# A change to a kernel

A Trainium2 kernel in Tile for eight cores. Each change is traced through the code before it is run; then its result is given, and at the end why.

## The inputs

From the reference program:

~~~python
kernel_name = 'mk_flamingo_gated_d2_seqx_r4_644b22'
~~~

The reference program's inputs, by name, type and shape, before any split over the cores:

~~~text
x: bfloat16 [8, 256, 256]
ctx_1024: bfloat16 [8, 77, 256]
g_xattn: bfloat16 [2]
g_ffn: bfloat16 [2]
L0_xattn_Wq: bfloat16 [256, 256]
L0_xattn_Wkv: bfloat16 [512, 256]
L0_xattn_Wout: bfloat16 [256, 256]
L0_xattn_bout: bfloat16 [256]
L0_ffn_w1: bfloat16 [8, 256, 704]
L0_ffn_w3: bfloat16 [8, 256, 704]
L0_ffn_w2: bfloat16 [8, 704, 256]
L1_xattn_W_q: bfloat16 [256, 256]
L1_xattn_b_q: bfloat16 [256]
L1_xattn_W_k: bfloat16 [256, 256]
L1_xattn_b_k: bfloat16 [256]
L1_xattn_W_v: bfloat16 [256, 256]
L1_xattn_b_v: bfloat16 [256]
L1_xattn_W_o: bfloat16 [256, 256]
L1_xattn_b_o: bfloat16 [256]
L1_ffn_ln_g: bfloat16 [256]
L1_ffn_ln_b: bfloat16 [256]
L1_ffn_Wr: bfloat16 [256, 7]
L1_ffn_W1: bfloat16 [7, 256, 1024]
L1_ffn_W3: bfloat16 [7, 256, 1024]
L1_ffn_W2: bfloat16 [7, 1024, 256]
L1_ffn_W1s: bfloat16 [256, 1024]
L1_ffn_W3s: bfloat16 [256, 1024]
L1_ffn_W2s: bfloat16 [1024, 256]
~~~

## The kernel

This version passes the check below.

~~~python
import numpy as np
import ml_dtypes
import concourse.bass as bass
import concourse.tile as tile
from concourse import mybir
BF = mybir.dt.bfloat16
F16 = mybir.dt.float16
F32 = mybir.dt.float32
ACT = mybir.ActivationFunctionType
ALU = mybir.AluOpType
AX = mybir.AxisListType
GROUPS = [list(range(8))]
EPS = 1e-5
CAP = 732
def input_shard_spec():
    c8 = ("core_a", "core_b", "hbm")
    return {
        "x": (None, c8, None),
        "ctx_1024": (c8, None, None),
        "L0_ffn_w1": (c8, None, None),
        "L0_ffn_w3": (c8, None, None),
        "L0_ffn_w2": (c8, None, None),
    }
def _consts():
    p = np.arange(128)
    ident = np.eye(128)
    blk = p // 32
    same = (blk[:, None] == blk[None, :]).astype(np.float64)
    tri = same * (p[:, None] < p[None, :])
    trif = (p[:, None] < p[None, :]).astype(np.float64)
    iota = np.tile(np.arange(1, 129), (128, 1))
    bs = np.zeros((128, 16))
    wl = np.zeros((128, 4, 128))
    for j in range(2):
        bs[p, 8 * j + 4 * j + p // 32] = 1.0
        for b in range(8):
            wl[b, 2 * j] = b < 4 * j + p // 32
            wl[b, 2 * j + 1] = b == 4 * j + p // 32
    i8 = np.tile(np.arange(8), (128, 1))
    cb = np.concatenate([ident, tri, trif, iota, bs, wl.reshape(128, 512), i8], axis=1).astype(ml_dtypes.bfloat16)
    cf = np.zeros((128, 204), np.float32)
    for q in range(2):
        cf[:, q] = ((p // 16) % 2 == q)
        cf[:, 2 + q] = ((p // 32) % 2 == q)
    cf[:, 4] = -0.5
    cf[:, 5] = -0.5
    for g in range(4):
        cf[:, 6 + g] = (p // 32 == g)
    cf[:, 12:140] = np.eye(128)
    cf[p, 140 + (p // 64) * 32 + p % 32] = 1.0
    return cb, cf
def kernel(tc, ins, outs):
    nc = tc.nc
    out = outs[0]
    V, S, T, G, SY = nc.vector, nc.scalar, nc.tensor, nc.gpsimd, nc.sync
    cb_np, cf_np = _consts()
    cb_d = nc.inline_tensor(cb_np, name="cb_tab")
    cf_d = nc.inline_tensor(cf_np, name="cf_tab")
    ids_d = nc.inline_tensor(np.arange(8, dtype=np.float32), name="ids_tab")
    with tc.sbuf_pool(name="sb", bufs=1) as sb, tc.psum_pool(name="ps", bufs=1) as pp:
        def st(shape, dt, name, bufs=1, tag=None):
            return sb.tile(shape, dt, name=name, tag=tag or name, bufs=bufs)
        def pa(name):
            return pp.tile([128, 2, 512], F32, name=name, tag="A", bufs=2)
        NB = {"b": 2, "av": 2}
        def pb(name, dt=F32, tag="b"):
            return pp.tile([128, 512] if dt == F32 else [128, 1024], dt, name=name, tag=tag, bufs=NB[tag])
        cb = st([128, 1048], BF, "cb")
        cf = st([128, 204], F32, "cf")
        xb = st([128, 2, 256], BF, "xb")
        ctx = st([77, 256], BF, "ctx")
        Wn = {}
        def ldw(name, rows, eng=SY):
            t = st([128, rows // 128, 256], BF, "ld_" + name)
            eng.dma_start(out=t[:], in_=ins[name].rearrange("(n p) d -> p n d", p=128))
            Wn[name] = t
        warm = st([1, 2], F32, "warm")
        V.memset(warm[:], 0.0)
        mhalf = st([128, 1], F32, "mhalf")
        G.memset(mhalf[:], -0.5)
        SY.dma_start(out=xb[:, 0, :], in_=ins["x"][0:4].rearrange("b s d -> (b s) d"))
        S.dma_start(out=ctx[:], in_=ins["ctx_1024"][0])
        SY.dma_start(out=cb[:, 0:128], in_=cb_d[:, 0:128])
        ldw("L0_xattn_Wkv", 512, S)
        S.activation(warm[:, 1:2], warm[:, 0:1], ACT.Exp)
        SY.dma_start(out=xb[:, 1, :], in_=ins["x"][4:8].rearrange("b s d -> (b s) d"))
        ldw("L0_xattn_Wq", 256)
        SY.dma_start(out=cf[:], in_=cf_d[:, :])
        for nm in ("L1_xattn_W_k", "L1_xattn_W_v"):
            ldw(nm, 256)
        bqk = st([1, 512], BF, "bqk")
        SY.dma_start(out=bqk[:, 0:256], in_=ins["L1_xattn_b_q"][:].unsqueeze(0))
        SY.dma_start(out=bqk[:, 256:512], in_=ins["L1_xattn_b_k"][:].unsqueeze(0))
        gt = st([128, 4], BF, "gt")
        SY.dma_start(out=gt[:, 0:2], in_=ins["g_xattn"][:].unsqueeze(0).to_broadcast([128, 2]))
        SY.dma_start(out=gt[:, 2:4], in_=ins["g_ffn"][:].unsqueeze(0).to_broadcast([128, 2]))
        bob = st([128, 2, 256], BF, "bob")
        SY.dma_start(out=bob[:, 0, :], in_=ins["L0_xattn_bout"][:].unsqueeze(0).to_broadcast([128, 256]))
        SY.dma_start(out=bob[:, 1, :], in_=ins["L1_xattn_b_o"][:].unsqueeze(0).to_broadcast([128, 256]))
        ldw("L0_xattn_Wout", 256)
        for nm in ("L1_xattn_W_q", "L1_xattn_W_o"):
            ldw(nm, 256)
        bcol = st([128, 4], BF, "bcol")
        with nc.allow_non_contiguous_dma(reason="bias columns"):
            for i, nm in enumerate(("L1_ffn_ln_g", "L1_ffn_ln_b")):
                SY.dma_start(out=bcol[:, 2 * i:2 * i + 2], in_=ins[nm].rearrange("(h p) -> p h", p=128))
            bvc = st([128, 2], BF, "bvc")
            SY.dma_start(out=bvc[:], in_=ins["L1_xattn_b_v"].rearrange("(h p) -> p h", p=128))
            wr = st([128, 2, 7], BF, "wr")
            SY.dma_start(out=wr[:], in_=ins["L1_ffn_Wr"].rearrange("(k p) e -> p k e", p=128))
        SY.dma_start(out=cb[:, 128:1048], in_=cb_d[:, 128:1048])
        w1 = st([128, 2, 768], BF, "w1")
        w3 = st([128, 2, 768], BF, "w3")
        G.memset(w1[:, :, 704:768], 0.0)
        G.memset(w3[:, :, 704:768], 0.0)
        w2 = st([128, 6, 256], BF, "w2")
        SY.dma_start(out=w1[:, :, 0:704], in_=ins["L0_ffn_w1"][0].rearrange("(k p) f -> p k f", p=128))
        SY.dma_start(out=w3[:, :, 0:704], in_=ins["L0_ffn_w3"][0].rearrange("(k p) f -> p k f", p=128))
        SY.dma_start(out=w2[:, 0:5, :], in_=ins["L0_ffn_w2"][0, 0:640, :].rearrange("(n p) d -> p n d", p=128))
        SY.dma_start(out=w2[0:64, 5, :], in_=ins["L0_ffn_w2"][0, 640:704, :])
        pid = nc.sync.partition_id()
        eix = st([128, 1], F32, "eix")
        SY.dma_start(out=eix[:], in_=ids_d[bass.ds(pid, 1)].unsqueeze(0).to_broadcast([128, 1]))
        def load_expert(w1d, w3d, w2d):
            a = st([128, 2, 1024], BF, "We1", bufs=5)
            b = st([128, 2, 1024], BF, "We3", bufs=5)
            c = st([128, 8, 256], BF, "We2", bufs=5)
            SY.dma_start(out=a[:], in_=w1d.rearrange("(k p) f -> p k f", p=128))
            SY.dma_start(out=b[:], in_=w3d.rearrange("(k p) f -> p k f", p=128))
            SY.dma_start(out=c[:], in_=w2d.rearrange("(n p) d -> p n d", p=128))
            return a, b, c
        def load_routed(e):
            return load_expert(ins["L1_ffn_W1"][e], ins["L1_ffn_W3"][e], ins["L1_ffn_W2"][e])
        Wsh = load_expert(ins["L1_ffn_W1s"], ins["L1_ffn_W3s"], ins["L1_ffn_W2s"])
        We = [load_routed(e) for e in range(4)]
        ctxT = st([128, 2, 80], BF, "ctxT")
        onesr = st([1, 512], BF, "onesr")
        G.memset(onesr[:], 1.0)
        own = []
        for l in range(2):
            k_own = st([128, 2, 2, 80], BF, f"kown{l}")
            v_own = st([77, 2, 16, 17], BF, f"vown{l}")
            G.memset(v_own[:, 0, :, 16:17], 1.0)
            G.memset(v_own[:, 1, :, 16:17], 0.0)
            G.memset(k_own[:, :, :, 77:80], 0.0)
            own.append((k_own, v_own))
        Kt = [st([128, 8, 2, 2, 80], BF, f"K{l}") for l in range(2)]
        Vt = [st([77, 8, 2, 16, 17], BF, f"V{l}") for l in range(2)]
        iota, i8c = cb[:, 384:512], cb[:, 1040:1048]
        ident = cb[:, 0:128]
        identf = st([128, 128], F32, "identf")[:]
        V.tensor_copy(identf, ident)
        ident16 = st([128, 128], F16, "ident16")
        V.tensor_copy(ident16[:], ident)
        tg = st([128, 6], F32, "tg")
        S.activation(tg[:, 0:4], gt[:], ACT.Tanh)
        V.tensor_scalar(tg[:, 4:5], tg[:, 2:3], scalar1=0.5, scalar2=None, op0=ALU.mult)
        bcf = st([128, 4], F32, "bcf")
        sel = st([128, 64], BF, "sel")
        V.tensor_copy(sel[:], cf[:, 140:204])
        def wT(name):
            t = Wn[name]
            rows = t.shape[1] * 128
            o = st([128, 2, rows], BF, "T_" + name)
            for h in range(rows // 256):
                ps = pb("wt", BF)
                psv = ps[:].rearrange("p (k o) -> p k o", k=2)
                for k in range(2):
                    for oo in range(2):
                        T.transpose(psv[:, k, oo * 128:(oo + 1) * 128], t[:, 2 * h + oo, k * 128:(k + 1) * 128], ident)
                (V.tensor_copy if h == 0 else S.copy)(o[:, :, h * 256:(h + 1) * 256], psv[:, :, 0:256])
            return o
        def ctx_tr():
            ps = pb("ct", BF, "av")
            for k in range(2):
                T.transpose(ps[:, k * 80:k * 80 + 77], ctx[:, k * 128:(k + 1) * 128], cb[0:77, 0:77])
            V.tensor_copy(ctxT[:, :, 0:77], ps[:, 0:160].rearrange("p (k t) -> p k t", k=2)[:, :, 0:77])
        def make_k(l, WkT):
            ps = pb("kk", F32, "av")
            for half in range(2):
                o = ps[:, half * 80:half * 80 + 77]
                for k in range(2):
                    T.matmul(o, lhsT=WkT[:, k, half * 128:(half + 1) * 128],
                             rhs=ctxT[:, k, 0:77], start=(k == 0), stop=(k == 1 and l == 0))
                if l == 1:
                    T.matmul(o, lhsT=bqk[0:1, 256 + half * 128:256 + (half + 1) * 128], rhs=onesr[0:1, 0:77],
                             start=False, stop=True)
            pv = ps[:, 0:160].rearrange("p (h t) -> p h t", h=2)[:, :, 0:77]
            k_own = own[l][0]
            S.copy(k_own[:, 0, :, 0:77], pv)
            V.tensor_sub(k_own[:, 1, :, 0:77], pv, k_own[:, 0, :, 0:77])
        def make_v(l, WvT, voff):
            ps = pb("vv", F32, "av")
            for k in range(2):
                T.matmul(ps[0:77, 0:256], lhsT=ctxT[:, k, 0:77],
                         rhs=WvT[:, k, voff:voff + 256], start=(k == 0), stop=(k == 1))
            pv = ps[0:77, 0:256].rearrange("p (h d) -> p h d", h=16)
            v_own = own[l][1]
            S.copy(v_own[:, 0, :, 0:16], pv)
            V.tensor_sub(v_own[:, 1, :, 0:16], pv, v_own[:, 0, :, 0:16])
        def share_kv(l):
            with tc.collective(replica_groups=GROUPS, shared_outs=[Kt[l][:], Vt[l][:]], sems=2) as cc:
                a = cc.remote_dma_broadcast_einops(Kt[l][:].rearrange("p r q h t -> p r (q h t)"), own[l][0][:].rearrange("p q h t -> p (q h t)"),
                                                   remote_sem=cc.sems[0], repeat="R p c -> S p R c")
                b = cc.remote_dma_broadcast_einops(Vt[l][:].rearrange("p r q h d -> p r (q h d)"), own[l][1][:].rearrange("p q h d -> p (q h d)"),
                                                   remote_sem=cc.sems[1], repeat="R p c -> S p R c")
                cc.wait_inc(cc.sems[0], a, acquire=[Kt[l][:]])
                cc.wait_inc(cc.sems[1], b, acquire=[Vt[l][:]])
        def stats(xin, nm):
            bs = st([128, 6], F32, "bs", bufs=2)
            mv = st([128, 2], F32, "mv", bufs=2)
            V.bn_stats(bs[:], xin)
            V.bn_aggr(mv[:], bs[:])
            return mv
        def rstd(vap, e0=EPS, mul=1.0):
            r = st([128, 1], F32, "rs", bufs=2)
            if mul == 1.0:
                V.tensor_scalar(r[:], vap, scalar1=e0, scalar2=None, op0=ALU.add)
            else:
                V.tensor_scalar(r[:], vap, scalar1=mul, scalar2=e0, op0=ALU.mult, op1=ALU.add)
            G.tensor_tensor(r[:], r[:], mhalf[:], op=ALU.pow)
            return r
        def ln_n(xin, nm):
            mv = stats(xin, nm)
            r = rstd(mv[:, 1:2])
            xn = st([128, 256], F32, "xn", bufs=2)
            V.tensor_scalar(xn[:], xin, scalar1=mv[:, 0:1], scalar2=r[:], op0=ALU.subtract, op1=ALU.mult)
            return xn
        def tr_n(xn):
            xh = st([128, 2, 128], BF, "xh", bufs=2)
            xl = st([128, 2, 128], BF, "xl", bufs=2)
            ps = pb("xt")
            psv = ps[:, 0:256].rearrange("p (k t) -> p k t", k=2)
            for k in range(2):
                T.transpose(psv[:, k, :], xn[:, k * 128:(k + 1) * 128], identf)
            S.copy(xh[:], psv)
            V.tensor_sub(xl[:], psv, xh[:])
            return xh, xl
        def ln_t(xin, nm):
            return tr_n(ln_n(xin, nm))
        def qproj(l, j, xhl, WqT):
            qh = st([128, 2, 4, 2, 32], BF, "qh", bufs=2)
            ql = st([128, 2, 4, 2, 32], BF, "ql", bufs=2)
            psq = pb("q", F32, "av")
            for half in range(2):
                o = psq[:, half * 128:half * 128 + 128]
                for ti, xt in enumerate(xhl):
                    for k in range(2):
                        last = T.matmul(o, lhsT=WqT[:, k, half * 128:(half + 1) * 128], rhs=xt[:, k, :],
                                 start=(ti == 0 and k == 0), stop=(ti == 1 and k == 1 and l == 0))
                if l == 1:
                    last = T.matmul(o, lhsT=bqk[0:1, half * 128:(half + 1) * 128], rhs=onesr[0:1, 0:128], start=False, stop=True)
            ov = psq[:, 0:256].rearrange("p (h b s) -> p (h b) s", h=2, b=4)
            hv, lv = [t[:].rearrange("p h b a s -> p (h b) a s") for t in (qh, ql)]
            for par in range(2):
                S.activation(hv[:, :, par, :], ov, ACT.Copy, scale=cf[:, par:par + 1])
            for par in range(2):
                lst = V.scalar_tensor_tensor(lv[:, :, par, :], ov, cf[:, par:par + 1], hv[:, :, par, :],
                                       op0=ALU.mult, op1=ALU.subtract)
            return qh, ql, last, lst
        def S1(c):
            j, gg = c["j"], c["gg"]
            qh, ql = c["q"][0:2]
            Kx = c["K"]
            sc = c["sc"] = pa("sc")
            for half in range(2):
                for i2 in range(2):
                    o0 = (2 * i2 + half) * 77
                    for ti, (qq, kk) in enumerate(((qh, 0), (ql, 0), (qh, 1))):
                        for bb in range(2):
                            b = 2 * i2 + bb
                            for gl in range(2):
                                r0 = 32 * (2 * gg + gl)
                                T.matmul(sc[64 * bb:64 * bb + 64, gl, o0:o0 + 77],
                                         lhsT=qq[r0:r0 + 32, half, b, :, :].rearrange("p a s -> p (a s)"),
                                         rhs=Kx[r0:r0 + 32, 4 * j + b, kk, half, 0:77],
                                         start=(half == 0 and i2 == 0 and ti == 0), stop=(ti == 2),
                                         tile_position=(r0, 64 * bb), skip_group_check=True)
            scv = sc[:, :, 0:308].rearrange("p h (g k) -> p h g k", g=4)
            mx = st([128, 8], F32, "mx", bufs=2)
            V.tensor_reduce(mx[:].rearrange("p (h g) -> p h g", h=2), scv, axis=AX.X, op=ALU.max)
            sm = c["sm"] = st([128, 2, 4, 77], F32, "sm", bufs=2)
            V.tensor_tensor(sm[:], scv, mx[:].rearrange("p (h g) -> p h g", h=2).unsqueeze(3).to_broadcast([128, 2, 4, 77]), op=ALU.subtract)
        def S2(c):
            pr = c["pr"] = st([128, 8, 77], F16, "pr", bufs=2)
            c["exp"] = S.activation(pr[:].rearrange("p g k -> p (g k)"), c["sm"][:].rearrange("p h g k -> p (h g k)"), ACT.Exp, scale=0.25)
        def S3(c):
            pr = c["pr"]
            pt = pb("pt", F16)
            for pi in range(8):
                T.transpose(pt[0:77, pi * 128:(pi + 1) * 128], pr[:, pi, :], ident16[:])
            pts = c["pts"] = st([77, 8, 128], F16, "pts", bufs=2)
            ptv = pt[0:77, :].rearrange("p (g x) -> p g x", g=8)
            (S.copy if c["gg"] and not c["j"] else V.tensor_copy)(pts[:], ptv)
        def S4(c):
            j, gg, pts, Vx = c["j"], c["gg"], c["pts"], c["V"]
            av = pb("av", F32, "av")
            for i2 in range(2):
                for half in range(2):
                    for gl in range(2):
                        pi = 4 * half + 2 * gg + gl
                        a0 = ((i2 * 2 + half) * 2 + gl) * 34
                        for ti in range(2):
                            for bb in range(2):
                                T.matmul(av[64 * bb:64 * bb + 64, a0:a0 + 34], lhsT=pts[:, gl * 4 + i2 * 2 + half, 64 * bb:64 * bb + 64],
                                         rhs=Vx[:, 4 * j + 2 * i2 + bb, ti, 2 * pi:2 * pi + 2, :].rearrange("p a d -> p (a d)"),
                                         start=(ti == 0), stop=(ti == 1))
            avv = av[:, 0:272].rearrange("p (g a d) -> p g a d", g=8, a=2)
            ri = st([128, 8], F32, "ri", bufs=2)
            V.reciprocal(ri[:], avv[:, :, 0, 16])
            rm = st([128, 8, 2], F32, "rm", bufs=2)
            V.tensor_tensor(rm[:], ri[:].unsqueeze(2).to_broadcast([128, 8, 2]),
                            cf[:, 2:4].unsqueeze(1).to_broadcast([128, 8, 2]), op=ALU.mult)
            on = st([128, 4, 4, 16], F32, "on", bufs=2)
            V.tensor_tensor(on[:], av[:, 0:272].rearrange("p (c e d) -> p c e d", c=4, e=4)[:, :, :, 0:16],
                            rm[:].rearrange("p (c g) a -> p c (g a)", c=4).unsqueeze(3).to_broadcast([128, 4, 4, 16]), op=ALU.mult)
            onf = on[:].rearrange("p c e d -> p c (e d)")
            S.copy(c["on"][0][:, :, gg], onf)
            V.tensor_sub(c["on"][1][:, :, gg], onf, c["on"][0][:, :, gg])
        def S5(c, tag):
            o2 = c["on"]
            ot = pb("ot", F32, tag)
            for q in range(2):
                for i2 in range(2):
                    for half in range(2):
                        T.matmul(ot[:, q * 256 + half * 128 + i2 * 64:q * 256 + half * 128 + (i2 + 1) * 64],
                                 lhsT=o2[q][:, i2 * 2 + half].rearrange("p g f -> p (g f)"), rhs=sel[:], start=True, stop=True)
            S.copy(c["o"][:].rearrange("p q h t -> p (q h t)"), ot[:])
        def attn(q, K, Vx, hooks, proj_j):
            C = []
            for j in range(2):
                o = otiles()
                on = [st([128, 4, 2, 64], BF, f"on{q}", bufs=2) for q in "hl"]
                C += [dict(j=j, gg=gg, V=Vx, K=K, o=o, on=on) for gg in range(2)]
            def s1(i):
                C[i]["q"] = q[i // 2]
                S1(C[i])
            s1(0); s1(1)
            hooks[0]()
            S2(C[0]); S2(C[1]); S3(C[0])
            s1(2)
            hooks[1]()
            S4(C[0]); S3(C[1]); S2(C[2]); s1(3); S4(C[1]); S3(C[2]); S2(C[3])
            hooks[2]()
            S4(C[2]); S3(C[3]); S5(C[1], "b"); S4(C[3])
            hooks[3]()
            proj_j(0, C[0]["o"]); S5(C[3], "av")
            proj_j(1, C[3]["o"])
            return C
        def proj(j, o, WoT, tgcol, xin, xout):
            po = pb("po", F32, "av" if j else "b")
            for q in range(2):
                for half in range(2):
                    T.matmul(po[:, 0:256], lhsT=o[:, q, half, :], rhs=WoT[:, half, :], start=(q + half == 0), stop=(q + half == 2))
            V.scalar_tensor_tensor(xout, po[:, 0:256], tgcol, xin, op0=ALU.mult, op1=ALU.add)
        def otiles():
            return st([128, 2, 2, 128], BF, "ohl", bufs=2)
        def nop():
            pass
        def xtile(nm):
            return [st([128, 256], F32, f"{nm}{j}") for j in range(2)]
        x1 = xtile("x1")
        xns = [ln_n(xb[:, j, :], "a0") for j in range(2)]
        ctx_tr()
        WkvT = wT("L0_xattn_Wkv")
        make_k(0, WkvT)
        make_v(0, WkvT, 256)
        share_kv(0)
        WqT0 = wT("L0_xattn_Wq")
        q0 = [qproj(0, j, tr_n(xns[j]), WqT0) for j in range(2)]
        L1 = {}
        tb1 = st([128, 256], F32, "tb1")
        wr3 = st([128, 2, 3, 7], BF, "wr3")
        crb = st([128, 7], F32, "crb")
        xbb = xtile("xbb")
        def prep0():
            tb0 = st([128, 256], F32, "tb0")
            G.tensor_scalar(tb0[:], bob[:, 0, :], scalar1=tg[:, 0:1], scalar2=None, op0=ALU.mult)
            for j in range(2):
                G.tensor_tensor(xbb[j][:], tb0[:], xb[:, j, :], op=ALU.add)
            L1["wo0"] = wT("L0_xattn_Wout")
        def prep1():
            L1["k"], L1["v"] = [wT("L1_xattn_" + n) for n in ("W_k", "W_v")]
            make_k(1, L1["k"])
            make_v(1, L1["v"], 0)
            share_kv(1)
        def prep2():
            L1["q"], L1["o"] = [wT("L1_xattn_" + n) for n in ("W_q", "W_o")]
        def side():
            ps = pb("bo")
            for k in range(2):
                T.matmul(ps[:, 0:256], lhsT=bvc[:, k:k + 1].to_broadcast([128, 128]), rhs=L1["o"][:, k, :], start=(k == 0), stop=(k == 1))
            V.tensor_add(tb1[:], ps[:, 0:256], bob[:, 1, :])
            G.tensor_scalar(tb1[:], tb1[:], scalar1=tg[:, 1:2], scalar2=None, op0=ALU.mult)
            G.tensor_copy(bcf[:], bcol[:])
            wr32 = st([128, 2, 7], F32, "wr32")
            G.tensor_copy(wr32[:], wr[:])
            wg32 = st([128, 2, 7], F32, "wg32")
            for k in range(2):
                G.tensor_scalar(wg32[:, k, :], wr32[:, k, :], scalar1=bcf[:, k:k + 1], scalar2=None, op0=ALU.mult)
            bc32 = st([128, 2, 128], F32, "bc32")
            G.tensor_copy(bc32[:], bcf[:, 2:4].unsqueeze(2).to_broadcast([128, 2, 128]))
            avg = st([128, 128], F32, "avg")
            G.memset(avg[:], 1.0 / 256.0)
            for k in range(2):
                T.matmul(ps[:, 256:263], lhsT=bc32[:, k, :], rhs=wr32[:, k, :], start=(k == 0), stop=(k == 1))
            for k in range(2):
                T.matmul(ps[:, 264:271], lhsT=avg[:], rhs=wg32[:, k, :], start=(k == 0), stop=(k == 1))
            V.tensor_copy(crb[:], ps[:, 256:263])
            V.tensor_tensor(wg32[:], wg32[:], ps[:, 264:271].unsqueeze(1).to_broadcast([128, 2, 7]), op=ALU.subtract)
            for q in range(3):
                G.tensor_copy(wr3[:, :, q, :], wg32[:])
                if q < 2:
                    G.tensor_tensor(wg32[:], wg32[:], wr3[:, :, q, :], op=ALU.subtract)
        attn(q0, Kt[0], Vt[0], (lambda: None, prep0, prep1, prep2),
                   lambda j, o: proj(j, o, L1["wo0"], tg[:, 0:1], xbb[j][:], x1[j][:]))
        x2 = xtile("x2")
        def ffn_gu(j, xhl, h0, f0, np_):
            gu = pa("gu") if np_ == 2 else pb("gu1", F32, "av")[:].unsqueeze(1)
            for pc in range(np_):
                for wi, w in ((0, w1), (1, w3)):
                    for fi in range(2):
                        f = f0 + 2 * pc + fi
                        for ti in range(2):
                            for k in range(2):
                                T.matmul(gu[:, pc, wi * 256 + fi * 128:wi * 256 + (fi + 1) * 128], lhsT=w[:, k, f * 128:(f + 1) * 128], rhs=xhl[ti][:, k, :],
                                         start=(k == 0 and ti == 0), stop=(k == 1 and ti == 1))
                sg = st([128, 256], F32, "sgf", bufs=3)
                hf = st([128, 256], F32, "hf", bufs=3)
                S.activation(sg[:], gu[:, pc, 0:256], ACT.Tanh, scale=0.5)
                V.scalar_tensor_tensor(hf[:], sg[:], 1.0, gu[:, pc, 0:256], op0=ALU.add, op1=ALU.mult)
                V.tensor_mul(hf[:], hf[:], gu[:, pc, 256:512])
                fa = f0 + 2 * pc
                hh = h0[0][:, fa:fa + 2, :].rearrange("p f t -> p (f t)")
                S.copy(hh, hf[:])
                (V if j == 1 and fa == 4 else G).tensor_tensor(h0[1][:, fa:fa + 2, :].rearrange("p f t -> p (f t)"), hf[:], hh, op=ALU.subtract)
        x2b = xtile("x2b")
        def ffn_down(j, h0):
            po = pb("po")
            for f in range(6):
                m = 128 if f < 5 else 64
                for ti in range(2):
                    T.matmul(po[:, 0:256], lhsT=h0[ti][0:m, f, :], rhs=w2[0:m, f, :],
                             start=(f == 0 and ti == 0), stop=(f == 5 and ti == 1))
            return po
        def ffn_res(j, po):
            V.scalar_tensor_tensor(x2[j][:], po[:, 0:256], tg[:, 4:5], x1[j][:], op0=ALU.mult, op1=ALU.add)
            return G.tensor_tensor(x2b[j][:], x2[j][:], tb1[:], op=ALU.add)
        h0 = [[st([128, 6, 128], BF, f"h0{q}", bufs=2) for q in "hl"] for j in range(2)]
        xf = [ln_t(x1[0][:], "f0")]
        ffn_gu(0, xf[0], h0[0], 0, 2)
        xf.append(ln_t(x1[1][:], "f0"))
        ffn_gu(0, xf[0], h0[0], 4, 1)
        ffn_gu(1, xf[1], h0[1], 0, 2)
        side()
        ffn_res(0, ffn_down(0, h0[0]))
        ffn_gu(1, xf[1], h0[1], 4, 1)
        q1 = [qproj(1, 0, ln_t(x2[0][:], "a1"), L1["q"])]
        with tc.issue_after(q1[0][2].ins):
            po1 = ffn_down(1, h0[1])
        with tc.issue_after(q1[0][3].ins):
            xb_last = ffn_res(1, po1)
        x3 = xtile("x3")
        C1 = attn(q1, Kt[1], Vt[1], (lambda: q1.append(qproj(1, 1, ln_t(x2[1][:], "a1"), L1["q"])), nop, nop, nop),
                   lambda j, o: proj(j, o, L1["o"], tg[:, 1:2], x2b[j][:], x3[j][:]))
        hT = st([128, 2, 256], BF, "hT")
        zb = st([128, 2, 256], BF, "zb")
        lg = st([128, 2, 8], F32, "lg")
        G.memset(lg[:], -1e30)
        idf = st([128, 2, 2], F32, "idf")
        dd = st([128, 2], F32, "dd")
        Mb = st([128, 2, 2, 7], BF, "Mb")
        Ms = st([128, 2, 7], BF, "Ms")
        tp = st([128, 2, 7], F32, "tp")
        OH = st([128, 2, 7, 128], BF, "OH", tag="w1")
        cnt = st([8, 16], F32, "cnt")
        G.memset(cnt[:], 0.0)
        call = st([8, 8, 16], F32, "call")
        onesb = st([128, 128], BF, "onesb")
        G.memset(onesb[:], 1.0)
        zrow = st([1, 512], BF, "zrow")
        G.memset(zrow[:], 0.0)
        rm8 = st([8, 8], F32, "rm8")
        with tc.issue_after(xb_last.ins):
            G.tensor_scalar(rm8[:], i8c[0:8, :], scalar1=eix[0:8, :], scalar2=None, op0=ALU.is_lt)
        XB = st([8, 3, 16], BF, "XB")
        G.memset(XB[:], 0.0)
        with tc.issue_after(C1[3]["exp"].ins):
            S.activation(warm[:, 1:2], warm[:, 0:1], ACT.Silu)
        def router(j):
            xh, xl = tr_n(x3[j])
            psr = pb("lgp")
            for ti, xt in enumerate((xh, xl)):
                for k in range(2):
                    T.matmul(psr[:, 0:21], lhsT=xt[:, k, :], rhs=wr3[:, k].rearrange("p q e -> p (q e)"),
                             start=(ti + k == 0), stop=(ti + k == 2))
            mv = stats(x3[j][:], "m")
            r = rstd(mv[:, 1:2], e0=EPS * EPS, mul=1.0 + EPS)
            l3 = st([128, 7], F32, "l3", bufs=2)
            V.tensor_reduce(l3[:], psr[:, 0:21].rearrange("p (q e) -> p e q", q=3), axis=AX.X, op=ALU.add)
            V.scalar_tensor_tensor(lg[:, j, 0:7], l3[:], r[:], crb[:], op0=ALU.mult, op1=ALU.add)
            m8 = st([128, 8], F32, "m8", bufs=2)
            ix = st([128, 8], mybir.dt.uint32, "ix", bufs=2)
            V.max(m8[:], lg[:, j, :])
            V.max_index(ix[:], m8[:], lg[:, j, :])
            V.tensor_copy(idf[:, j, :], ix[:, 0:2])
            V.tensor_tensor(Mb[:, j], i8c[:, 0:7].unsqueeze(1).to_broadcast([128, 2, 7]), idf[:, j].unsqueeze(2).to_broadcast([128, 2, 7]), op=ALU.is_equal)
            V.tensor_scalar(zb[:, j, :], x3[j][:], scalar1=mv[:, 0:1], scalar2=r[:], op0=ALU.subtract, op1=ALU.mult)
            V.tensor_sub(dd[:, j:j + 1], m8[:, 1:2], m8[:, 0:1])
        acc = pb("acc", F32, "av")
        T.matmul(acc[:], lhsT=onesr[0:1, 0:128], rhs=zrow[:], start=True, stop=False, skip_group_check=True)
        def mlp_in(rhs, A, B):
            r = []
            for f2 in range(2):
                gu = pa("gu")
                for fi in range(4):
                    f = 4 * f2 + fi
                    for wi, w in ((0, A), (1, B)):
                        for k in range(2):
                            T.matmul(gu[:, wi, fi * 128:(fi + 1) * 128], lhsT=w[:, k, f * 128:(f + 1) * 128], rhs=rhs(k),
                                     start=(k == 0), stop=(k == 1))
                sg = st([128, 512], BF, "sg", bufs=3, tag="sgf")
                S.activation(sg[:], gu[:, 0, :], ACT.Silu)
                r.append((sg, gu))
            return r
        def mlp_mul(r, name):
            h = st([128, 8, 128], BF, name, bufs=2, tag="he")
            for f2, (sg, gu) in enumerate(r):
                V.tensor_mul(h[:, 4 * f2:4 * f2 + 4, :].rearrange("p f t -> p (f t)"), sg[:], gu[:, 1, :])
            return h
        def shared_in(j):
            pz = pb("zt", BF)
            for k in range(2):
                T.transpose(pz[:, k * 128:(k + 1) * 128], zb[:, j, k * 128:(k + 1) * 128], ident)
            for k in range(2):
                S.activation(hT[:, k, j * 128:(j + 1) * 128], pz[:, k * 128:(k + 1) * 128], ACT.Identity,
                             scale=bcf[:, k:k + 1], bias=bcf[:, 2 + k:3 + k])
            return mlp_in(lambda k: hT[:, k, j * 128:(j + 1) * 128], Wsh[0], Wsh[1])
        def shared_out(j, h):
            for f in range(8):
                T.matmul(acc[:, j * 256:(j + 1) * 256], lhsT=h[:, f, :], rhs=Wsh[2][:, f, :], start=False, stop=False, skip_group_check=True)
        router(0)
        router(1)
        pc = pb("cnt")
        for j in range(2):
            T.matmul(pc[0:8, 0:14], lhsT=cb[:, 512 + 8 * j:520 + 8 * j], rhs=Mb[:, j].rearrange("p c e -> p (c e)"), start=(j == 0), stop=(j == 1))
        cnt_ev = V.tensor_copy(cnt[:, 0:14], pc[0:8, 0:14])
        with tc.collective(replica_groups=GROUPS, shared_outs=[call[:]], sems=1) as cc:
            i1 = cc.remote_dma_broadcast_einops(call[:], cnt[:], remote_sem=cc.sems[0], repeat="R p c -> S p R c")
            cc.wait_inc(cc.sems[0], i1, acquire=[call[:]])
        def weights():
            with nc.allow_low_precision(reason="counts of at most 256 are exact"):
                V.tensor_reduce(XB[:, 0, 0:14], call[:].rearrange("p r c -> p c r")[:, 0:14, :], axis=AX.X, op=ALU.add)
            cm = st([8, 8, 14], F32, "cm")
            V.tensor_tensor(cm[:], call[:, :, 0:14], rm8[:].unsqueeze(2).to_broadcast([8, 8, 14]), op=ALU.mult)
            with nc.allow_low_precision(reason="counts of at most 256 are exact"):
                V.tensor_reduce(XB[:, 1, 0:14], cm[:].rearrange("p r c -> p c r"), axis=AX.X, op=ALU.add)
            V.tensor_copy(XB[:, 2, 7:14], XB[:, 0, 0:7])
            pg = pb("gp")
            T.matmul(pg[:, 0:28], lhsT=cb[:, 128:256], rhs=Mb[:].rearrange("p j c e -> p (j c e)"), start=True, stop=False, skip_group_check=True)
            for j in range(2):
                o = pg[:, j * 14:j * 14 + 14]
                T.matmul(o, lhsT=cb[0:8, 528 + 256 * j:656 + 256 * j], rhs=XB[:, 0, 0:14], start=False, stop=False, skip_group_check=True)
                T.matmul(o, lhsT=cb[0:8, 656 + 256 * j:784 + 256 * j], rhs=XB[:, 1, 0:14], start=False, stop=False, skip_group_check=True)
                T.matmul(o, lhsT=onesb[0:8, :], rhs=XB[:, 2, 0:14], start=False, stop=True, skip_group_check=True)
            km = st([128, 2, 2, 7], F32, "km")
            for j in range(2):
                V.scalar_tensor_tensor(km[:, j].rearrange("p c e -> p (c e)"), pg[:, j * 14:j * 14 + 14], float(CAP),
                                       Mb[:, j].rearrange("p c e -> p (c e)"), op0=ALU.is_lt, op1=ALU.mult)
            V.tensor_add(Ms[:], km[:, :, 0], km[:, :, 1])
            pj = pb("pos")
            T.matmul(pj[:, 0:14], lhsT=cb[:, 256:384], rhs=Ms[:].rearrange("p j e -> p (j e)"), start=True, stop=False, skip_group_check=True)
            T.matmul(pj[:, 7:14], lhsT=onesb[:], rhs=Ms[:, 0], start=False, stop=True, skip_group_check=True)
            tpi = V.scalar_tensor_tensor(tp[:].rearrange("p j e -> p (j e)"), pj[:, 0:14], 1.0, Ms[:].rearrange("p j e -> p (j e)"), op0=ALU.add, op1=ALU.mult)
            xT = gather(0, OH)
            th = st([128, 2], F32, "th")
            S.activation(th[:], dd[:], ACT.Tanh, scale=0.5)
            gat = st([128, 2, 2], F32, "gat")
            for c in range(2):
                V.tensor_scalar(gat[:, :, c], th[:], scalar1=0.5 if c else -0.5, scalar2=0.5, op0=ALU.mult, op1=ALU.add)
            V.tensor_tensor(km[:].rearrange("p j c e -> p (j c) e"), km[:].rearrange("p j c e -> p (j c) e"),
                            gat[:].rearrange("p j c -> p (j c)").unsqueeze(2).to_broadcast([128, 4, 7]), op=ALU.mult)
            wt = st([128, 2, 7], F32, "wt")
            V.tensor_add(wt[:], km[:, :, 0], km[:, :, 1])
            return wt, xT, tpi
        def gather(e, oh):
            V.tensor_tensor(oh[:, :, e, :], iota.unsqueeze(1).to_broadcast([128, 2, 128]),
                            tp[:, :, e:e + 1].to_broadcast([128, 2, 128]), op=ALU.is_equal)
            px = pb("px")
            for k in range(2):
                for j in range(2):
                    T.matmul(px[:, k * 128:(k + 1) * 128], lhsT=zb[:, j, k * 128:(k + 1) * 128], rhs=oh[:, j, e, :], start=(j + k == 0), stop=(j == 1), skip_group_check=True)
            xT = st([128, 2, 128], BF, "xT", bufs=2)
            S.activation(xT[:, 0, :], px[:, 0:128], ACT.Identity, scale=bcf[:, 0:1], bias=bcf[:, 2:3])
            V.tensor_scalar(xT[:, 1, :], px[:, 128:256], scalar1=bcf[:, 1:2], scalar2=bcf[:, 3:4], op0=ALU.mult, op1=ALU.add)
            return xT
        def down(h, W):
            py = pb("py", F32, "av")
            for f in range(8):
                T.matmul(py[:, 0:256], lhsT=h[:, f, :], rhs=W[:, f, :], start=(f == 0), stop=(f == 7))
            y = st([128, 256], BF, "y", bufs=2)
            S.copy(y[:], py[:, 0:256])
            return y
        def spread(e, oh, wt):
            og = st([128, 2, 128], BF, "og", bufs=2)
            G.tensor_tensor(og[:], oh[:, :, e, :], wt[:, :, e].unsqueeze(2).to_broadcast([128, 2, 128]), op=ALU.mult)
            pc = pb("pc", BF)
            for j in range(2):
                T.transpose(pc[:, j * 128:(j + 1) * 128], og[:, j, :], ident)
            ct = st([128, 256], BF, "ct", bufs=2)
            V.tensor_copy(ct[:], pc[:, 0:256])
            return ct
        def combine(ct, y, last):
            for j in range(2):
                T.matmul(acc[:, j * 256:(j + 1) * 256], lhsT=ct[:, j * 128:(j + 1) * 128], rhs=y[:], start=False, stop=last, skip_group_check=True)
        sh0 = shared_in(0)
        wt, xT, tpi = weights()
        with tc.issue_after(cnt_ev.ins):
            hs0 = mlp_mul(sh0, "hs")
        shared_out(0, hs0)
        sh1 = shared_in(1)
        with tc.issue_after(tpi.ins):
            hs1 = mlp_mul(sh1, "hs")
        shared_out(1, hs1)
        We.append(load_routed(4))
        for e in range(7):
            r = mlp_in(lambda k: xT[:, k, :], We[e][0], We[e][1])
            h = mlp_mul(r, "he")
            xn_ = gather(e + 1, OH) if e < 6 else None
            ct = spread(e, OH, wt)
            y = down(h, We[e][2])
            combine(ct, y, e == 6)
            if e < 2:
                We.append(load_routed(5 + e))
            xT = xn_
        obs = [st([128, 256], BF, f"ob{j}") for j in range(2)]
        oall = [st([128, 8, 256], BF, f"oall{j}") for j in range(2)]
        for j in range(2):
            V.scalar_tensor_tensor(obs[j][:], acc[:, j * 256:(j + 1) * 256], tg[:, 3:4], x3[j][:], op0=ALU.mult, op1=ALU.add)
        with tc.collective(replica_groups=GROUPS, shared_outs=[oall[0][:], oall[1][:]], sems=2) as cc:
            inc = [cc.remote_dma_broadcast_einops(oall[j][:], obs[j][:], remote_sem=cc.sems[j], repeat="R p c -> S p R c") for j in range(2)]
            for j in range(2):
                cc.wait_inc(cc.sems[j], inc[j], acquire=[oall[j][:]])
        for b in range(8):
            j, b4 = b // 4, b % 4
            (SY if b % 2 else S).dma_start(out=out[b].rearrange("(r s) d -> s r d", r=8), in_=oall[j][b4 * 32:b4 * 32 + 32, :, :])
~~~

## The check

Each version is built for the chip and then run in the instruction-level simulator with its race detector on. The run must end, and the outputs must be finite and agree with the reference within bounds. A version can fail by a data race, a semaphore race, a deadlock, NaN or inf, wrong values, a read of memory that it has not written, or a refusal by the build. The simulator fills memory that was never written with NaN and refuses most reads of bytes that still belong to an earlier tile. Tile gives a tile its slot at its first write; tiles of one tag take their slots in the order in which the code first writes them, while other ready work may be reordered; a deadlock over slots is found when the kernel is built.

## Change 1, to the kernel above

~~~diff
--- before.py
+++ after.py
@@ -33,11 +33,11 @@
     wl = np.zeros((128, 4, 128))
     for j in range(2):
         bs[p, 8 * j + 4 * j + p // 32] = 1.0
-        for b in range(8):
-            wl[b, 2 * j] = b < 4 * j + p // 32
-            wl[b, 2 * j + 1] = b == 4 * j + p // 32
+        for rb in range(64):
+            wl[rb, 2 * j] = rb % 8 < 4 * j + p // 32
+            wl[rb, 2 * j + 1] = rb % 8 == 4 * j + p // 32
     i8 = np.tile(np.arange(8), (128, 1))
-    cb = np.concatenate([ident, tri, trif, iota, bs, wl.reshape(128, 512), i8], axis=1).astype(ml_dtypes.bfloat16)
+    cb = np.concatenate([ident, tri, trif, iota, bs, wl.reshape(128, 512), i8, p[:, None] // 8], axis=1).astype(ml_dtypes.bfloat16)
     cf = np.zeros((128, 204), np.float32)
     for q in range(2):
         cf[:, q] = ((p // 16) % 2 == q)
@@ -65,7 +65,7 @@
         NB = {"b": 2, "av": 2}
         def pb(name, dt=F32, tag="b"):
             return pp.tile([128, 512] if dt == F32 else [128, 1024], dt, name=name, tag=tag, bufs=NB[tag])
-        cb = st([128, 1048], BF, "cb")
+        cb = st([128, 1049], BF, "cb")
         cf = st([128, 204], F32, "cf")
         xb = st([128, 2, 256], BF, "xb")
         ctx = st([77, 256], BF, "ctx")
@@ -108,7 +108,7 @@
             SY.dma_start(out=bvc[:], in_=ins["L1_xattn_b_v"].rearrange("(h p) -> p h", p=128))
             wr = st([128, 2, 7], BF, "wr")
             SY.dma_start(out=wr[:], in_=ins["L1_ffn_Wr"].rearrange("(k p) e -> p k e", p=128))
-        SY.dma_start(out=cb[:, 128:1048], in_=cb_d[:, 128:1048])
+        SY.dma_start(out=cb[:, 128:1049], in_=cb_d[:, 128:1049])
         w1 = st([128, 2, 768], BF, "w1")
         w3 = st([128, 2, 768], BF, "w3")
         G.memset(w1[:, :, 704:768], 0.0)
@@ -473,18 +473,20 @@
         Ms = st([128, 2, 7], BF, "Ms")
         tp = st([128, 2, 7], F32, "tp")
         OH = st([128, 2, 7, 128], BF, "OH", tag="w1")
-        cnt = st([8, 16], F32, "cnt")
+        cnt = st([8, 16], BF, "cnt")
         G.memset(cnt[:], 0.0)
-        call = st([8, 8, 16], F32, "call")
+        call = st([64, 16], BF, "call")
         onesb = st([128, 128], BF, "onesb")
         G.memset(onesb[:], 1.0)
         zrow = st([1, 512], BF, "zrow")
         G.memset(zrow[:], 0.0)
-        rm8 = st([8, 8], F32, "rm8")
+        rm = st([64, 1], F32, "rkm")
+        wp = st([64, 2, 128], BF, "wp")
         with tc.issue_after(xb_last.ins):
-            G.tensor_scalar(rm8[:], i8c[0:8, :], scalar1=eix[0:8, :], scalar2=None, op0=ALU.is_lt)
-        XB = st([8, 3, 16], BF, "XB")
-        G.memset(XB[:], 0.0)
+            G.tensor_tensor(rm[:], cb[0:64, 1048:1049], eix[0:64, :], op=ALU.is_lt)
+            wlv = cb[0:64, 528:1040].rearrange("p (j q t) -> p j q t", j=2, q=2)
+            G.tensor_scalar(wp[:], wlv[:, :, 1, :], scalar1=rm[:], scalar2=None, op0=ALU.mult)
+            G.tensor_tensor(wp[:], wp[:], wlv[:, :, 0, :], op=ALU.add)
         with tc.issue_after(C1[3]["exp"].ins):
             S.activation(warm[:, 1:2], warm[:, 0:1], ACT.Silu)
         def router(j):
@@ -540,33 +542,25 @@
             for f in range(8):
                 T.matmul(acc[:, j * 256:(j + 1) * 256], lhsT=h[:, f, :], rhs=Wsh[2][:, f, :], start=False, stop=False, skip_group_check=True)
         router(0)
+        sh0 = shared_in(0)
         router(1)
         pc = pb("cnt")
         for j in range(2):
             T.matmul(pc[0:8, 0:14], lhsT=cb[:, 512 + 8 * j:520 + 8 * j], rhs=Mb[:, j].rearrange("p c e -> p (c e)"), start=(j == 0), stop=(j == 1))
         cnt_ev = V.tensor_copy(cnt[:, 0:14], pc[0:8, 0:14])
         with tc.collective(replica_groups=GROUPS, shared_outs=[call[:]], sems=1) as cc:
-            i1 = cc.remote_dma_broadcast_einops(call[:], cnt[:], remote_sem=cc.sems[0], repeat="R p c -> S p R c")
+            i1 = cc.remote_dma_broadcast_einops(call[:], cnt[:], remote_sem=cc.sems[0], repeat="R p c -> S (R p) c")
             cc.wait_inc(cc.sems[0], i1, acquire=[call[:]])
         def weights():
-            with nc.allow_low_precision(reason="counts of at most 256 are exact"):
-                V.tensor_reduce(XB[:, 0, 0:14], call[:].rearrange("p r c -> p c r")[:, 0:14, :], axis=AX.X, op=ALU.add)
-            cm = st([8, 8, 14], F32, "cm")
-            V.tensor_tensor(cm[:], call[:, :, 0:14], rm8[:].unsqueeze(2).to_broadcast([8, 8, 14]), op=ALU.mult)
-            with nc.allow_low_precision(reason="counts of at most 256 are exact"):
-                V.tensor_reduce(XB[:, 1, 0:14], cm[:].rearrange("p r c -> p c r"), axis=AX.X, op=ALU.add)
-            V.tensor_copy(XB[:, 2, 7:14], XB[:, 0, 0:7])
             pg = pb("gp")
             T.matmul(pg[:, 0:28], lhsT=cb[:, 128:256], rhs=Mb[:].rearrange("p j c e -> p (j c e)"), start=True, stop=False, skip_group_check=True)
             for j in range(2):
                 o = pg[:, j * 14:j * 14 + 14]
-                T.matmul(o, lhsT=cb[0:8, 528 + 256 * j:656 + 256 * j], rhs=XB[:, 0, 0:14], start=False, stop=False, skip_group_check=True)
-                T.matmul(o, lhsT=cb[0:8, 656 + 256 * j:784 + 256 * j], rhs=XB[:, 1, 0:14], start=False, stop=False, skip_group_check=True)
-                T.matmul(o, lhsT=onesb[0:8, :], rhs=XB[:, 2, 0:14], start=False, stop=True, skip_group_check=True)
+                T.matmul(o, lhsT=wp[:, j, :], rhs=call[:, 0:14], start=False, stop=False, skip_group_check=True)
+                T.matmul(o[:, 7:14], lhsT=onesb[0:64, :], rhs=call[:, 0:7], start=False, stop=True, skip_group_check=True)
             km = st([128, 2, 2, 7], F32, "km")
-            for j in range(2):
-                V.scalar_tensor_tensor(km[:, j].rearrange("p c e -> p (c e)"), pg[:, j * 14:j * 14 + 14], float(CAP),
-                                       Mb[:, j].rearrange("p c e -> p (c e)"), op0=ALU.is_lt, op1=ALU.mult)
+            V.scalar_tensor_tensor(km[:].rearrange("p j c e -> p (j c e)"), pg[:, 0:28], float(CAP),
+                                   Mb[:].rearrange("p j c e -> p (j c e)"), op0=ALU.is_lt, op1=ALU.mult)
             V.tensor_add(Ms[:], km[:, :, 0], km[:, :, 1])
             pj = pb("pos")
             T.matmul(pj[:, 0:14], lhsT=cb[:, 256:384], rhs=Ms[:].rearrange("p j e -> p (j e)"), start=True, stop=False, skip_group_check=True)
@@ -613,7 +607,6 @@
         def combine(ct, y, last):
             for j in range(2):
                 T.matmul(acc[:, j * 256:(j + 1) * 256], lhsT=ct[:, j * 128:(j + 1) * 128], rhs=y[:], start=False, stop=last, skip_group_check=True)
-        sh0 = shared_in(0)
         wt, xT, tpi = weights()
         with tc.issue_after(cnt_ev.ins):
             hs0 = mlp_mul(sh0, "hs")
~~~

### Trace

1. The hunks, in order.
 - `_consts`: the `wl` loop covers 64 rows with `rb % 8`, and `cb` gains a column `p // 8`.
 - `cb` tile: 1048 becomes 1049 columns, and its second DMA ends at 1049.
 - `cnt` becomes BF [8, 16]; `call` becomes BF [64, 16]. `rm8` and `XB` go. `rm` (tag `rkm`, [64, 1] F32) and `wp` ([64, 2, 128] BF) arrive, with three GpSimd instructions under `issue_after(xb_last.ins)`.
 - `sh0 = shared_in(0)` moves between `router(0)` and `router(1)`. This touches PSUM tags `b` and `A` and SBUF tag `sgf`.
 - The collective's pattern becomes `"R p c -> S (R p) c"`.
 - `weights()` loses its reduces and `cm`; per `j` three matmuls become two, and the `km` instruction pair becomes one.

2. Column arithmetic of `cb`. The parts are 128 + 128 + 128 + 128 = 512, then `bs` 16 (512:528), `wl` 512 (528:1040), `i8` 8 (1040:1048), and the new one at 1048:1049. `p[:, None] // 8` is (128, 1), so the concatenation is legal; its values 0 to 15 are exact in bf16. `i8c = cb[:, 1040:1048]` still names the same columns. The DMA `cb[:, 128:1049]` writes column 1048 before GpSimd reads it, and Tile tracks that dependency. The byte offset 2096 is a multiple of 2, which is the element alignment that the Trainium skill's SBUF page asks for.

3. Is the mask right? Row rb of `call` should be rank rb // 8, batch rb % 8. `rm[rb] = (rb // 8 < eix)`. Row 0 gives 0 < id, row 37 gives 4 < id, row 63 gives 7 < id, which is never true. `eix` is broadcast to 128 rows by its DMA, so rows 0 to 63 exist. Previously `rm8` compared `i8c` (the rank along the free axis) with the same `eix`, so the condition is the same.

4. Is `wlv` split the right way? `wl.reshape(128, 512)` places index 2j + q at column (2j + q)·128, and `"p (j q t) -> p j q t"` with j = 2, q = 2 leaves t = 128. So q = 0 is "batch less than the token's batch" and q = 1 is "equal". `wp = equal * rm + less` is at most 1, because the two conditions exclude each other. At rb = 37, j = 1, p = 40: rb % 8 = 5 and 4j + p // 32 = 5, so equal = 1, less = 0, and wp = (4 < id). That is the earlier-rank part of the same batch. At rb = 1, j = 1, p = 40: 1 < 5, so wp = 1 for any id. Both agree with the old two-term sum.

5. Are the three GpSimd operands legal? All lie in SBUF, none in PSUM. `G.tensor_tensor` with one BF and one F32 input also occurs in `G.tensor_tensor(xbb[j][:], tb0[:], xb[:, j, :], ...)`. The comparison is elementwise on [64, 1]. The pointer scalar `rm[:]` is F32 with 64 rows, matching the input's 64 rows. `wp` is written and then updated in place at the same elements. The GPSIMD page warns that consecutive Pool instructions are no barrier between Q7 cores; here each core reads only its own partitions, and Tile places semaphores on the tracked dependencies as well. `issue_after(xb_last.ins)` points only backwards, to an instruction in the FFN part, so no cycle follows.

6. Are counts exact in bf16? `bs` selects 32 partitions per batch and each `j`. Batch 4j + p // 32 receives tokens from one `j` only, so a count per rank, batch, choice and expert is at most 32. `V.tensor_copy(cnt[:, 0:14], pc[0:8, 0:14])` therefore writes exact integers. The matmul accumulates in fp32. The removed `allow_low_precision` blocks covered only the removed reduces; a copy to bf16 is no accumulation. `G.memset(cnt[:], 0.0)` still fills columns 14 and 15 before the send.

7. Does the broadcast fill all of `call`? The source is p = 8, c = 16; R = 8 ranks gives (R p) = 64, the tile's partition count. Rank 0 writes rows 0:8, rank 4 rows 32:40, rank 7 rows 56:64, each 32 bytes long. The slices are disjoint and together cover all 64 rows.
 The DMA page warns that an SBUF pattern whose non-leading dim steps partitions mis-addresses. For one sender R is fixed, so its destination is eight consecutive rows with the partition in dim 0 and a start that depends on the rank. The warning concerns `(k p) f -> p k f`, where k steps in a later dim; that shape does not arise if R becomes a start offset. How the helper lowers a rank on the partition axis is not printed, so this remains a small uncertainty. The wait `cc.wait_inc(cc.sems[0], i1, acquire=[call[:]])` is unchanged and uses the increment that the helper returns.

8. Are the new matmuls correct? `lhsT=wp[:, j, :]` is [64, 128] BF and `rhs=call[:, 0:14]` is [64, 14] BF: both start at partition 0, and the contraction is 64. The output is 128 partitions by 14 columns. The old third term added `XB[:, 2, 7:14]`, a copy of first-choice totals, summed over 8 rows. The new `onesb[0:64, :]` against `call[:, 0:7]` sums the same counts over ranks and batches into `o[:, 7:14]`. For j = 1, `o[:, 7:14]` is columns 21:28, which are the second choice of j = 1, as layout (j c e) requires.

9. Do the flags hold? The first matmul on `pg[:, 0:28]` has `start=True` and sets the bits of 28 columns on all four quadrants. The later ones, without start, add. Columns 0:7 and 14:21 never receive `stop=True`. Could that spoil the read? The PSUM page says the last flag has no observable effect, and the retained `pj` group likewise closes only columns 7:14 before 0:14 is read. No other group opens in that bank before `km` reads it, since live tiles never share a bank.

10. Merged `km`: output, `pg[:, 0:28]` and `Mb` all flatten to 28 contiguous columns in order j c e. One tensor input is in PSUM and one in SBUF, which respects the limit of one PSUM tensor input. `km` is then fully written before `Ms` and the later gating read it.

11. Does the moved `shared_in(0)` lose an input or block a slot? It reads `zb[:, 0]`, which `router(0)` writes; `bcf`, which `side()` wrote; `Wsh`, loaded early; and `hT[:, :, 0:128]`, which it writes itself. All precede it.
 Tag `b`, two slots, is now first written as xt0, lgp0, zt0, xt1, lgp1, cnt, gp, pos, px. zt0 takes xt0's slot after its copy and subtract; xt1 takes lgp0's after the `l3` reduce; lgp1 takes zt0's after the two Identity activations. None of these readers depends on a later allocation.

12. Tag `A`, two slots: `shared_in(0)` takes both, after the last two `sc` tiles of the attention are read. They are freed by `mlp_mul(sh0)`, which is ordered after `cnt_ev`. `cnt_ev` needs `router(1)` and `cnt`, which use tag `b` only, so holding both `A` slots cannot stop it. `weights()` uses no `A` slot either. `sh1` takes the slots after `hs0`, and `hs1` follows `tpi`, which needs the counts but no `A` slot. Tag `sgf` with three slots holds two from `sh0` and then one or two from `sh1`, after `hs0`. No cycle closes.

13. Leftovers and space: `rm8`, `XB` and `cm` have no remaining reader. The outer `rm` does not collide with `S4`, which assigns its own local `rm` under another tag. Removed tiles exceed `wp` (512 bytes) plus `rkm`: `call` alone shrinks from 512 to 32 bytes, and `cm` (448) and `XB` (96) vanish. `cb` grows by 2 bytes.

14. Weighing: every arithmetic step reproduces the old rank order, and slots, flags and operands close. The riskiest new access is the remote write into rank-dependent partitions of `call`; it is closed by 8 × 8 = 64 disjoint rows and the unchanged `acquire=[call[:]]`, with only the unseen helper left open. No fault was found, so the forecast is that the version passes.

Verdict before the run: it passes the check (chance of passing: 87 in 100).

### Result

The version was refused by the build.

~~~text
AssertionError: tensor_tensor on nc.gpsimd: is_lt with in0 dt.bfloat16, in1 dt.float32 and out dt.float32 has no Pool-engine datapath: with a floating-point out the Pool engine runs only pow, or add, subtract and mult on floating-point inputs (neuron-cc: NCC_IBIR766 "the Pool engine only supports pow/add/subtract/mult for float TensorTensor", or NCC_IXCG966 / NCC_IXCG083 when in0 is a 32- or 64-bit integer); use nc.vector.tensor_tensor
~~~

## Trying a fix

The message names a tensor_tensor on nc.gpsimd with is_lt, in0 bfloat16, in1 float32 and out float32. That is `G.tensor_tensor(rm[:], cb[0:64, 1048:1049], eix[0:64, :], op=ALU.is_lt)`: `cb` is BF, `eix` and `rm` are F32. With a floating-point output, Pool tensor_tensor runs only pow, add, subtract and mult, so a compare is refused. Step 5 leaned on the `xbb` instruction, which shows mixed dtypes only for add. Change 1 set the fault off by turning the passing `rm8` instruction, a `G.tensor_scalar` with is_lt, into a tensor_tensor. A repair that keeps the engine has to compute `p // 8 < eix` in a form Pool accepts. Returning to tensor_scalar, with `eix[0:64, :]` as pointer scalar, keeps the engine and the `issue_after` order, which the suggested `nc.vector` would not. The other Pool tensor_tensor here adds, and the other Vector compares are unaffected.

~~~diff
--- before.py
+++ after.py
@@ -484,5 +484,5 @@
         wp = st([64, 2, 128], BF, "wp")
         with tc.issue_after(xb_last.ins):
-            G.tensor_tensor(rm[:], cb[0:64, 1048:1049], eix[0:64, :], op=ALU.is_lt)
+            G.tensor_scalar(rm[:], cb[0:64, 1048:1049], scalar1=eix[0:64, :], scalar2=None, op0=ALU.is_lt)
             wlv = cb[0:64, 528:1040].rearrange("p (j q t) -> p j q t", j=2, q=2)
             G.tensor_scalar(wp[:], wlv[:, :, 1, :], scalar1=rm[:], scalar2=None, op0=ALU.mult)
~~~

The patched line has the same form and dtypes as the old `rm8` compare: BF input, F32 pointer scalar, F32 output. It writes the same 64 values, so the mask arithmetic stands, and no tile, slot or semaphore count changes. The following mult and add on `wp` are allowed operations. What the refusal may have hidden is the broadcast pattern `S (R p) c`, which places the rank on the partition axis and has not yet been exercised. Chance of passing: 86 in 100.

The patched version passed the check.

The pass confirms that the `tensor_scalar` form is accepted, and that the mask, the bf16 counts and the `S (R p) c` broadcast, which the forecast named as the open risk, hold in the check; the patched version was not run on a chip. The patch cures the fault. It gives up no overlap and no part of the change: engine and `issue_after` order stay. The printed code shows no other place to mend.

## Why change 1 failed

The rule comes from the build's message: which operations Pool offers depends on the instruction kind and the dtypes of its output and inputs, and a compare is not among those of a floating-point `tensor_tensor`. Before the change, `G.tensor_scalar(rm8[:], i8c[0:8, :], scalar1=eix[0:8, :], ...)` took `eix` as a per-partition scalar, so the instruction was of another kind, in which the build accepted the compare.

On a chip. The build refuses this version, so no program exists and nothing reaches a chip.

The trace in hindsight. Step 5 went wrong: "`G.tensor_tensor` with one BF and one F32 input also occurs in `G.tensor_tensor(xbb[j][:], tb0[:], xb[:, j, :], ...)`." It matched the dtypes and left the operation unchecked. The printed code gave a warning: every GpSimd `tensor_tensor` in the passing kernel uses `pow`, `add`, `subtract` or `mult`. Its other `is_lt` uses, and the `is_equal` ones, are `V.` instructions, and its single GpSimd comparison is the `tensor_scalar` on `rm8`. That pattern proves no rule, but it showed `is_lt` in a Pool `tensor_tensor` to be without precedent.

The uncertainty that step 7 left open, the rank on the partition axis, did not decide the case: the patched version, which differs in one line, passed. Step 14's "slots, flags and operands close" came too early, because the operation itself had not been tested against its engine.

To carry over. When a change adds or rewrites a GpSimd `tensor_tensor`, check the operation together with the instruction kind and the dtypes; with a floating-point output the message allows a Pool `tensor_tensor` only pow, or add, subtract and mult on floating-point inputs.
